# A change to a kernel

A Trainium2 kernel in raw Bass. Each change is traced through the code before it is run; then its result is given, and at the end why.

## The reference

~~~python
import numpy as np
import jax
import jax.numpy as jnp
def _softmax(x, axis=-1):
    return jax.nn.softmax(x, axis=axis)
def _gelu(x):
    return jax.nn.gelu(x, approximate=True)
def _silu(x):
    return jax.nn.silu(x)
def _sigmoid(x):
    return jax.nn.sigmoid(x)
def _layernorm(x, axis=-1, eps=1e-05):
    m = jnp.mean(x, axis=axis, keepdims=True)
    v = jnp.var(x, axis=axis, keepdims=True)
    return (x - m) / jnp.sqrt(v + eps)
def _scatter_add(tgt, idx, src, axis=0):
    return tgt.at[idx].add(src)
def _segment_sum(src, seg, n):
    return jax.ops.segment_sum(src, seg, n)
kernel_name = 'mk_gnn_resnorm_d2_gnn_r8_6c278c'
def setup_inputs(seed: int=0):
    np.random.seed(seed)
    _w = jnp.asarray
    def _rec_inputs():
        import jax
        import jax.numpy as jnp
        _gk = jax.random.key(seed)
        x = -0.0002117 + 1 * jax.random.normal(jax.random.fold_in(_gk, 1), (6250, 512), jnp.float32)
        _s = jax.random.randint(jax.random.fold_in(_gk, 2), (50000,), 0, 6250, jnp.int32)
        _d = jax.random.randint(jax.random.fold_in(_gk, 3), (50000,), 0, 6250, jnp.int32)
        _loop = jnp.arange(6250, dtype=jnp.int32)
        src = jnp.concatenate([_s, _d, _loop])
        dst = jnp.concatenate([_d, _s, _loop])
        _o = jnp.argsort(dst, stable=True)
        src = src[_o]
        dst = dst[_o]
        return (x, src, dst)
    x, src, dst = _rec_inputs()
    def _L0_gnn_setup():
        import jax, jax.numpy as jnp
        import numpy as np
        N_NODES = 6250
        N_EDGES = 50000
        D = 512
        SELF_LOOP_W = 2.0
        def _gcn_layer(x, W, b, src, dst, n_nodes):
            h = x @ W
            ones = jnp.ones(src.shape[0], dtype=h.dtype)
            deg = jax.ops.segment_sum(ones, dst, num_segments=n_nodes) + SELF_LOOP_W
            dinv = jnp.where(deg > 0, jax.lax.rsqrt(deg), 0.0)
            norm = dinv[src] * dinv[dst]
            msgs = h[src] * norm[:, None]
            agg = jax.ops.segment_sum(msgs, dst, num_segments=n_nodes)
            agg = agg + h * (SELF_LOOP_W * dinv * dinv)[:, None]
            return agg + b
        key = jax.random.key(seed)
        k0, k1, k2, k3 = jax.random.split(key, 4)
        t_rep = jax.random.normal(k0, (N_NODES, D), dtype=jnp.float32)
        edge_index = jax.random.randint(k1, (2, N_EDGES), 0, N_NODES, dtype=jnp.int64)
        W1 = jax.random.normal(k2, (D, D), dtype=jnp.float32) / np.sqrt(D).astype(np.float32)
        b1 = jnp.zeros((D,), jnp.float32)
        W2 = jax.random.normal(k3, (D, D), dtype=jnp.float32) / np.sqrt(D).astype(np.float32)
        b2 = jnp.zeros((D,), jnp.float32)
        return {'t_rep': t_rep, 'edge_index': edge_index, 'W1': W1, 'b1': b1, 'W2': W2, 'b2': b2}
    _L0_gnn_all = _L0_gnn_setup()
    _L0_gnn_in = {k: v for k, v in _L0_gnn_all.items() if k in ('W1', 'b1', 'W2', 'b2')}
    del _L0_gnn_all
    def _L1_gnn_setup():
        import jax, jax.numpy as jnp
        import numpy as np
        N_NODES = 6250
        key = jax.random.key(seed)
        ks = jax.random.split(key, 5)
        d_in, d_out = (512, 512)
        n_edges = 100000
        x = jax.random.normal(ks[0], (N_NODES, d_in), dtype=jnp.float32)
        edge_index = jax.random.randint(ks[1], (2, n_edges), 0, N_NODES, dtype=jnp.int64)
        s = 1.0 / np.sqrt(d_in)
        W_l = jax.random.uniform(ks[2], (d_out, d_in), dtype=jnp.float32, minval=-s, maxval=s)
        b_l = jax.random.uniform(ks[3], (d_out,), dtype=jnp.float32, minval=-s, maxval=s)
        W_r = jax.random.uniform(ks[4], (d_out, d_in), dtype=jnp.float32, minval=-s, maxval=s)
        return {'x': x, 'edge_index': edge_index, 'W_l': W_l, 'b_l': b_l, 'W_r': W_r}
    _L1_gnn_all = _L1_gnn_setup()
    _L1_gnn_in = {k: v for k, v in _L1_gnn_all.items() if k in ('W_l', 'b_l', 'W_r')}
    del _L1_gnn_all
    return {'x': x, 'src': src, 'dst': dst, 'L0_gnn_W1': _L0_gnn_in['W1'], 'L0_gnn_b1': _L0_gnn_in['b1'], 'L0_gnn_W2': _L0_gnn_in['W2'], 'L0_gnn_b2': _L0_gnn_in['b2'], 'L1_gnn_W_l': _L1_gnn_in['W_l'], 'L1_gnn_b_l': _L1_gnn_in['b_l'], 'L1_gnn_W_r': _L1_gnn_in['W_r']}
def reference(x, src, dst, L0_gnn_W1, L0_gnn_b1, L0_gnn_W2, L0_gnn_b2, L1_gnn_W_l, L1_gnn_b_l, L1_gnn_W_r):
    import jax
    import jax.numpy as jnp
    def _L0_gnn_ref(t_rep, edge_index, W1, b1, W2, b2):
        import jax, jax.numpy as jnp
        import numpy as np
        N_NODES = 6250
        N_EDGES = 50000
        D = 512
        SELF_LOOP_W = 2.0
        def _gcn_layer(x, W, b, src, dst, n_nodes):
            h = x @ W
            ones = jnp.ones(src.shape[0], dtype=h.dtype)
            deg = jax.ops.segment_sum(ones, dst, num_segments=n_nodes) + SELF_LOOP_W
            dinv = jnp.where(deg > 0, jax.lax.rsqrt(deg), 0.0)
            norm = dinv[src] * dinv[dst]
            msgs = h[src] * norm[:, None]
            agg = jax.ops.segment_sum(msgs, dst, num_segments=n_nodes)
            agg = agg + h * (SELF_LOOP_W * dinv * dinv)[:, None]
            return agg + b
        src, dst = (edge_index[0], edge_index[1])
        x = _gcn_layer(t_rep, W1, b1, src, dst, N_NODES)
        x = jax.nn.relu(x)
        x = _gcn_layer(x, W2, b2, src, dst, N_NODES)
        x = jax.nn.relu(x)
        return x
    def _L1_gnn_ref(x, edge_index, W_l, b_l, W_r):
        import jax, jax.numpy as jnp
        import numpy as np
        N_NODES = 6250
        x_l = x @ W_l.T + b_l
        src, dst = (edge_index[0], edge_index[1])
        agg = jax.ops.segment_sum(x_l[src], dst, num_segments=N_NODES)
        deg = jax.ops.segment_sum(jnp.ones_like(src, dtype=x.dtype), dst, num_segments=N_NODES)
        out_l = agg / jnp.maximum(deg, 1.0)[:, None]
        out_r = x @ W_r.T
        return out_l + out_r
    edge_index = jnp.stack([src, dst])
    x = _layernorm(x + _L0_gnn_ref(x, edge_index, L0_gnn_W1, L0_gnn_b1, L0_gnn_W2, L0_gnn_b2), axis=-1)
    x = _layernorm(x + _L1_gnn_ref(x, edge_index, L1_gnn_W_l, L1_gnn_b_l, L1_gnn_W_r), axis=-1)
    return x
_drawn_inputs = setup_inputs
def setup_inputs(seed=0):
    import zlib
    import numpy as np
    out = dict(_drawn_inputs(seed))
    spreads = {'L0_gnn_b1': (0.0, 0.1), 'L0_gnn_b2': (0.0, 0.1)}
    factors = {'L1_gnn_b_l': 2.739}
    for name, (base, spread) in spreads.items():
        noise = np.random.default_rng([zlib.crc32(name.encode()), seed]).standard_normal(out[name].shape)
        drawn = base * np.exp(spread * noise) if base else spread * noise
        out[name] = jnp.asarray(drawn.astype(out[name].dtype))
    for name, factor in factors.items():
        out[name] = (out[name] * factor).astype(out[name].dtype)
    return out
~~~

## The kernel

This version passes the check below. Parts that the changes do not touch are left out, as marked.

~~~python
from contextlib import ExitStack
import concourse.bass as bass
from concourse import mybir
P = 128
D = 512
KD = D // P
CHUNKS = 4
GROUP = CHUNKS * P
SLOTS = 4
BODY = SLOTS * CHUNKS
SPLIT = 4
LAG = 2
MINE = 4
STAGE = 26
EPS = 1e-5
SELF_LOOP_W = 2.0
def gnn_program(nc, n_nodes, x, src, dst, dst_groups, w1, b1, w2, b2, wl, bl, wr, out):
    fp32 = mybir.dt.float32
    fp32r = mybir.dt.float32r
    bf16 = mybir.dt.bfloat16
    i32 = mybir.dt.int32
    ALU = mybir.AluOpType
    ACT = mybir.ActivationFunctionType
    AX = mybir.AxisListType
    TILES = -(-n_nodes // P)
    ROWS = TILES * P
    GROUPS = dst_groups.shape[0]
    BODIES = GROUPS // SLOTS
    COLS = GROUPS * CHUNKS
    HALVES = -(-GROUPS // P)
    GROWS = GROUPS // HALVES
    LAST = TILES - 1
    assert GROWS * HALVES == GROUPS and BODIES * SLOTS == GROUPS and TILES >= 6
    table = [nc.dram_tensor(f"table{n}", (ROWS, D), fp32, kind="Internal").ap() for n in range(3)]
    raw_dram = nc.dram_tensor("raw_ranges", (2, GROUPS), i32, kind="Internal").ap()
    range_dram = nc.dram_tensor("ranges_dram", (1, 2 * GROUPS + 1), i32, kind="Internal").ap()
    ctx = ExitStack()
    with ctx:
        def sb(name, shape, dt):
            return ctx.enter_context(nc.sbuf_tensor(name, shape, dt))
        def pb(name, shape, dt=fp32):
            return ctx.enter_context(nc.psum_tensor(name, shape, dt))
        def sem(name):
            return ctx.enter_context(nc.semaphore(name))
        mine = sb("mine", [P, MINE, D], fp32)
        stage = sb("stage", [P, STAGE, D], fp32)
# ... lines 47 to 54 left out
        agg_sb = sb("agg_sb", [P, D], fp32)
        aggT = sb("aggT", [P, D], fp32)
        pair = sb("pair", [P, 2, D], fp32)
        z = sb("z", [P, MINE, D], fp32)
        dst_rel = sb("dst_rel", [P, COLS], fp32)
        src_slot = sb("src_slot", [P, SLOTS, CHUNKS], i32)
        window = sb("window", [P, 2 * P], bf16)
        ident = sb("ident", [P, P], fp32)
        twice = sb("twice", [P, P], fp32)
        zeros = sb("zeros", [P, P], bf16)
# ... lines 65 to 67 left out
        rmean = sb("rmean", [P, TILES], fp32)
        share = sb("share", [P, TILES], fp32)
        stats = sb("stats", [P, 6], fp32)
# ... lines 71 to 88 left out
        node_hot = [early(BODY * P, bf16, 2).rearrange("p (c n) -> p c n", c=BODY) for _ in range(2)]
        tile_hot = [early(BODY * TILES, bf16, 2).rearrange("p (c n) -> p c n", c=BODY) for _ in range(2)]
        assert at[0] <= SLOTS * CHUNKS * D
        z_flat = z[:, :, :].rearrange("p a f -> p (a f)")
        raw_i = z_flat[0:1, 0:2 * GROUPS].bitcast(i32)
        raw_f = z_flat[0:1, 2 * GROUPS:4 * GROUPS]
        assert 4 * GROUPS <= MINE * D
        group_range = pair[:, 0, 0:2 * HALVES].bitcast(i32).rearrange("p (m a) -> p m a", m=2)
        range_i = pair[:, 1, 0:2 * HALVES].bitcast(i32).rearrange("p (m a) -> p m a", m=2)
        masked_f = agg_sb[0:1, 0:2 * GROUPS + 1] if 2 * GROUPS + 1 <= D else None
        masked_i = aggT[0:1, 0:2 * GROUPS + 1].bitcast(i32)
        steps_f = bias[0:1, 0:GROUPS]
        steps_g = bias[0:1, GROUPS:2 * GROUPS]
        worst = std[0:1, 0:1]
        worst2 = std[0:1, 1:2]
        keep = rstd[0:1, 0:1]
        lo_all = agg_sb[:, 0:GROUPS + 1]
        lo_raw = aggT[:, 0:GROUPS + 1].bitcast(i32)
        agg_ps = pb("agg_ps", [P, 2, D])
        turn_ps = pb("turn_ps", [P, D])
        turn2_ps = pb("turn2_ps", [P, D])
        prod_ps = pb("prod_ps", [P, 2, D])
        count_ps = pb("count_ps", [P, TILES])
        consts_made = sem("consts_made")
        edges_loaded = sem("edges_loaded")
        group_rows_loaded = sem("group_rows_loaded")
# ... lines 115 to 127 left out
        counted = sem("counted")
# ... lines 129 to 131 left out
        x_stored = sem("x_stored")
# ... lines 133 to 136 left out
        table_stored = [sem(f"table_stored{n}") for n in range(4)]
# ... lines 138 to 145 left out
        agg_taken = [sem(f"agg_taken{n}") for n in range(3)]
        own_taken = sem("own_taken")
        mine_loaded = [sem(f"mine_loaded{n}") for n in range(3)]
# ... lines 149 to 161 left out
        stored_to = [table[1], table[2], out]
        def passes_of(eng):
            return eng.value_load(ranges[0:1, 2 * GROUPS:2 * GROUPS + 1], min_val=1, max_val=TILES)
        def stand_alone(eng):
            eng.sem_inc(passed, 1)
        def as_tile(eng, value):
            tile = eng.alloc_register(f"tile{len(tiles)}")
            tiles.append(tile)
            eng.reg_mov(tile, value)
            return eng.snap(tile, min_val=0, max_val=LAST)
        def lo_of(eng, g, r):
            return as_tile(eng, eng.value_load(ranges[0:1, bass.ds(g, 1)], min_val=0, max_val=LAST) + r)
        def hi_of(eng, g, r):
            return as_tile(eng, eng.value_load(ranges[0:1, bass.ds(GROUPS + g, 1)], min_val=0, max_val=LAST) + r)
        def next_tile(eng, t):
            return as_tile(eng, t + 1)
        def back(eng, t, k):
            if isinstance(t, int):
                return t - k
            tile = eng.alloc_register(f"tile{len(tiles)}")
            tiles.append(tile)
            eng.reg_alu(tile, eng.snap(t - k), 0, ALU.max)
            return eng.snap(tile, min_val=0, max_val=LAST)
        in_rows = rows_flat.rearrange("p (t f) -> p t f", f=D)
        pieces = []
        for a0, a1, place, shift in ((0, STAGE, stage, 0), (STAGE, STAGE + 16, in_rows, STAGE),
                                     (STAGE + 16, 2 * STAGE, stage, STAGE + 16)):
            a1 = min(a1, TILES)
            for a in range(a0, a1, 7):
                b = min(a + 7, a1)
                pieces.append((a, b, place[:, a - shift:b - shift, :], place is in_rows, a0 > STAGE))
        assert len(pieces) <= 9 and TILES <= STAGE + 16 + 7
        def load_piece(eng, n):
            a, b, place, _, _ = pieces[n]
            eng.dma_start(place, x[a * P:b * P, :].rearrange("(t p) f -> p t f", p=P)).then_inc(x_loaded[n], 16)
        block = ctx.enter_context(nc.Block())
        @block.sync
        def _(sp):
# ... lines 200 to 225 left out
                    load_piece(sp, n)
            for n, (_, _, _, _, again) in enumerate(pieces):
                if again:
                    sp.wait_ge(x_stored, 16)
                    load_piece(sp, n)
            sp.wait_ge(ranges_loaded, 16)
            passes = passes_of(sp)
# ... lines 233 to 253 left out
        def _(pool):
            pool.iota(window[:, :], pattern=[[1, 2 * P]], base=0, channel_multiplier=0,
                      allow_small_or_imprecise_dtypes=True).then_inc(consts_made, 1)
            pool.memset(zeros[:, :], 0.0).then_inc(consts_made, 1)
            pool.memset(eps[:, :], EPS).then_inc(consts_made, 1)
            pool.memset(ident[:, :], 0.0).then_inc(consts_made, 1)
            pool.memset(twice[:, :], 0.0).then_inc(consts_made, 1)
            pool.wait_ge(consts_made, 5)
            for m, v in ((ident, 1.0), (twice, SELF_LOOP_W)):
                pool.affine_select(out=m[:, :], in_=m[:, :], compare_op=ALU.not_equal, fill=v, base=0,
                                   pattern=[[-1, P]], channel_multiplier=1).then_inc(consts_made, 1)
            pool.wait_ge(ranges_loaded, 16)
            passes = passes_of(pool)
            for layer in range(3):
                if layer == 0:
                    pool.wait_ge(x_stored, 16)
                pool.wait_ge(table_stored[layer], 16 * (len(pieces) - 1 if layer == 0 else TILES + MINE))
                base = pool.snap(passes * (layer * BODIES))
                with pool.Fori(0, passes) as r:
                    with pool.Fori(0, BODIES) as i:
                        n = pool.snap(base + r * BODIES + i)
                        for s in range(SLOTS):
                            pool.wait_ge(src_loaded[s], n * 16 + 16)
                            pool.wait_ge(lo_made, n * SLOTS + (s + 1))
                            stand_alone(pool)
                            for c in range(CHUNKS):
                                pool.indirect_dma_start(
                                    rows[:, s, c * D:(c + 1) * D], None, table[layer],
                                    bass.IndirectOffsetOnAxis(ap=src_slot[:, s, c:c + 1], axis=0))\
                                    .then_inc(gathered[s], 16)
        @block.scalar
        def _(act):
# ... lines 286 to 288 left out
            for n, (a, b, place, _, _) in enumerate(pieces):
                act.wait_ge(scaled, n + 1)
                act.dma_start(table[0][a * P:b * P, :].rearrange("(t p) f -> p t f", p=P), place)\
                   .then_inc(table_stored[0] if n else x_stored, 16)
            act.wait_ge(ranges_loaded, 16)
            passes = passes_of(act)
            seen = act.alloc_register("act_seen")
            for layer in range(3):
                normed = layer > 0
                def take_sums(t):
                    act.wait_ge(turned[layer], t + 1)
                    if layer == 2:
                        act.wait_ge(mine_loaded[layer], t * 16 + 16)
                        act.activation(pair[:, 0, :], mine[:, bass.ds(t % MINE, 1), :], ACT.Copy).then_inc(own_taken, 1)
                    act.wait_ge(agg_done[layer], t + 1)
                    act.activation(agg_sb[:, :], agg_ps[:, bass.ds(t % 2, 1), :], ACT.Identity,
                                   scale=scale_of[layer][:, bass.ds(t, 1)]).then_inc(agg_taken[layer], 1)
                def take_turned(k):
                    act.wait_ge(turned[layer], k + 2)
                    if layer == 2:
                        act.activation(pair[:, 1, :], turn2_ps[:, :], ACT.Copy)
                    act.activation(aggT[:, :], turn_ps[:, :], ACT.Copy).then_inc(aggT_made[layer], 1)
# ... lines 311 to 314 left out
                def load_x(k):
                    act.wait_ge(pair_free, k + 1)
                    act.dma_start(pair[:, bass.ds(k % 2, 1), :], x[bass.ds(k * P, P), :]).then_inc(pair_loaded, 16)
                def load_mine(k):
                    act.wait_ge(mine_loaded[layer], k * 16)
                    if layer == 2:
                        act.wait_ge(mine_free, k + 1)
                    act.dma_start(mine[:, bass.ds(k % MINE, 1), :], table[layer][bass.ds(k * P, P), :])\
                       .then_inc(mine_loaded[layer], 16)
                def store(k):
                    act.wait_ge(own_made[layer], k + 1)
                    act.wait_ge(table_stored[layer + 1], k * 16 + 16 * MINE)
                    act.dma_start(stored_to[layer][bass.ds(k * P, P), :], z[:, bass.ds(k % MINE, 1), :])\
                       .then_inc(table_stored[layer + 1], 16)
                def step(t):
                    take_sums(t)
                    load_mine(next_tile(act, t))
                    with act.If(t > 0):
                        take_turned(back(act, t, 1))
                    act.nop()
                    if layer == 1:
                        with act.If(t > 1):
                            k = back(act, t, 1)
                            act.wait_ge(pair_loaded, k * 16)
                            load_x(k)
                        act.nop()
                    if normed:
                        with act.If(t > 2):
                            take_root(back(act, t, 3))
                        act.nop()
                        with act.If(t > 4):
                            store(back(act, t, 5))
                        act.nop()
                    else:
                        with act.If(t > 2):
                            store(back(act, t, 3))
                        act.nop()
                if layer == 1:
                    act.dma_start(pair[:, 0, :], x[0:P, :]).then_inc(pair_loaded, 16)
                if layer == 0:
                    act.wait_ge(x_stored, 16)
                act.wait_ge(table_stored[layer], 16 * (len(pieces) - 1 if layer == 0 else TILES + MINE))
                act.dma_start(mine[:, 0, :], table[layer][0:P, :]).then_inc(mine_loaded[layer], 16)
                act.reg_mov(seen, 0)
                base = act.snap(passes * (layer * BODIES * SLOTS))
                before = [act.alloc_register(f"act_before{layer}_{s}") for s in range(SLOTS)]
                for s in range(SLOTS):
                    act.reg_mov(before[s], 0)
                with act.Fori(0, passes) as r:
                    with act.Fori(0, BODIES) as i:
                        n = act.snap(base + (r * BODIES + i) * SLOTS)
                        m = act.snap((passes * (layer * BODIES) + r * BODIES + i + 1) * (16 * CHUNKS))
                        for s in range(SLOTS):
                            act.wait_ge(split_free, n + (s + 1))
                            act.wait_ge(gathered[s], m)
                            act.activation(part_hi[:, s % SPLIT, :], rows[:, s, :], ACT.Copy).then_inc(hi_made, 1)
                            done = act.snap(before[(s - LAG) % SLOTS], min_val=0, max_val=LAST)
                            first = act.snap(seen, min_val=0, max_val=LAST)
                            with act.If(done > first):
                                with act.Fori(first, done) as t:
# ... lines 375 to 380 left out
                        step(as_tile(act, t))
                act.nop()
                t = LAST
                take_sums(t)
                take_turned(back(act, t, 1))
                if layer == 1:
                    act.wait_ge(pair_loaded, 16 * (t - 1))
                    load_x(back(act, t, 1))
# ... lines 389 to 400 left out
                else:
                    for k in range(t - 3, t + 1):
                        store(k)
            act.wait_ge(table_stored[3], 16 * (TILES + MINE))
        @block.vector
        def _(dve):
            chain = [0]
            def link(ins):
                chain[0] += 1
                ins.then_inc(dve_chain, 1)
                dve.wait_ge(dve_chain, chain[0])
# ... lines 412 to 443 left out
            link(dve.tensor_reduce(worst2, steps_g[:, 0:GROUPS - 1], AX.X, ALU.max))
            link(dve.tensor_scalar(worst, worst, 1.0, None, ALU.subtract))
            link(dve.tensor_tensor(worst, worst, worst2, ALU.max))
            link(dve.tensor_scalar(keep, worst, 1.0, None, ALU.is_lt))
            link(dve.tensor_scalar(masked_f[:, 0:2 * GROUPS], raw_f, keep, None, ALU.mult))
            link(dve.tensor_scalar(masked_f[:, 2 * GROUPS:2 * GROUPS + 1], keep, -float(TILES - 1), float(TILES),
                                   ALU.mult, ALU.add))
            dve.tensor_copy(masked_i, masked_f).then_inc(masked_made, 1)
            dve.wait_ge(counted, 1)
            link(dve.tensor_copy(rmean[:, :], count_ps[:, :]))
            dve.tensor_scalar(degree[:, :], rmean[:, :], SELF_LOOP_W, None, ALU.add).then_inc(degree_made, 1)
            link(dve.tensor_scalar(dinv[:, :], rmean[:, :], 1.0, None, ALU.max))
            link(dve.tensor_copy(share[:, :], rmean[:, :]))
# ... lines 457 to 482 left out
            for layer in range(3):
                def chained(ins):
                    ins.then_inc(linked, 1)
                    v = dve.snap(dve.snap(links) + 1)
                    dve.reg_mov(links, v)
                    dve.wait_ge(linked, v)
                    stand_alone(dve)
                def take_product(k):
                    dve.wait_ge(prod_done[layer], k + 1)
                    dve.wait_ge(table_stored[layer + 1], k * 16 + 16)
                    zk = z[:, bass.ds(k % MINE, 1), :]
                    pk = prod_ps[:, bass.ds(k % 2, 1), :]
                    bk = bias[:, :].rearrange("p (o f) -> p o f", o=1)
                    if layer < 2:
                        ins = dve.tensor_tensor(zk, pk, bk, ALU.add)
                    else:
                        ins = dve.scalar_tensor_tensor(out=zk, in0=bk, scalar=share[:, bass.ds(k, 1)], in1=pk,
                                                       op0=ALU.mult, op1=ALU.add)
                    ins.then_inc(prod_free[layer], 1)
                    dve.wait_ge(prod_free[layer], k + 3)
                def finish_first(k):
                    take_product(k)
                    zk = z[:, bass.ds(k % MINE, 1), :]
                    dve.tensor_scalar(zk, zk, 0.0,
                                      dinv[:, bass.ds(k, 1)], ALU.max, ALU.mult).then_inc(own_made[layer], 1)
                def take_stats(k):
                    take_product(k)
                    zk = z[:, bass.ds(k % MINE, 1), :]
                    if layer == 1:
                        dve.wait_ge(pair_loaded, k * 16 + 16)
                        ins = dve.scalar_tensor_tensor(out=zk, in0=zk, scalar=0.0, in1=pair[:, bass.ds(k % 2, 1), :],
                                                       op0=ALU.max, op1=ALU.add)
                        ins.then_inc(pair_free, 1)
                        dve.wait_ge(pair_free, k + 3)
                        stand_alone(dve)
                    else:
                        dve.tensor_tensor(zk, zk, mine[:, bass.ds(k % MINE, 1), :], ALU.add).then_inc(mine_free, 1)
                        dve.wait_ge(mine_free, k + (1 + MINE))
                        stand_alone(dve)
                    chained(dve.bn_stats(stats[:, :], z[:, bass.ds(k % MINE, 1), :]))
                    chained(dve.bn_aggr(moment[:, :], stats[:, :]))
                    dve.tensor_copy(moments[:, bass.ds(k % 2, 1), :], moment[:, :]).then_inc(stats_made[layer], 1)
                def norm(k):
                    dve.wait_ge(std_made[layer], k + 1)
                    chained(dve.reciprocal(rstd[:, bass.ds(k % 2, 1)], std[:, bass.ds(k % 2, 1)]))
                    zk = z[:, bass.ds(k % MINE, 1), :]
                    dve.tensor_scalar(zk, zk,
                                      moments[:, bass.ds(k % 2, 1), 0:1], rstd[:, bass.ds(k % 2, 1)],
                                      ALU.subtract, ALU.mult).then_inc(own_made[layer], 1)
                def step(t):
                    if layer == 0:
                        with dve.If(t > 1):
                            finish_first(back(dve, t, 2))
                        dve.nop()
                    else:
                        with dve.If(t > 3):
                            norm(back(dve, t, 4))
                        dve.nop()
                        with dve.If(t > 1):
                            take_stats(back(dve, t, 2))
                        dve.nop()
# ... lines 544 to 549 left out
                with dve.Fori(0, passes) as r:
                    with dve.Fori(0, BODIES) as i:
                        n = dve.snap(base + (r * BODIES + i) * SLOTS)
                        for s in range(SLOTS):
# ... lines 554 to 569 left out
                            dve.wait_ge(hi_made, n + (s + 1))
                            dve.tensor_tensor(part_lo[:, s % SPLIT, :], rows[:, s, :], part_hi[:, s % SPLIT, :],
                                              ALU.subtract).then_inc(lo_made, 1)
                            done = dve.snap(before[(s - LAG) % SLOTS], min_val=0, max_val=LAST)
                            first = dve.snap(seen, min_val=0, max_val=LAST)
                            with dve.If(done > first):
                                with dve.Fori(first, done) as t:
# ... lines 577 to 601 left out
        def _(pe):
# ... lines 603 to 608 left out
            pe.sem_inc(mine_free, MINE)
            for layer in range(3):
                pe.sem_inc(turned[layer], 1)
                pe.sem_inc(prod_free[layer], 2)
                pe.sem_inc(table_stored[layer + 1], 16 * MINE)
            pe.matmul(count_ps[:, :], zeros[:, :], zeros[:, 0:TILES], start=True, stop=False)
            with pe.Fori(0, BODIES // 2) as i:
                for s in range(2):
                    pe.wait_ge(node_hot_made, i * 2 + (s + 1))
                    pe.wait_ge(tile_hot_made, i * 2 + (s + 1))
                    for c in range(BODY):
                        last = pe.matmul(count_ps[:, :], node_hot[s][:, c, :], tile_hot[s][:, c, :], start=False, stop=False)
                    last.then_inc(hots_counted, 1)
            pe.matmul(count_ps[:, :], zeros[:, :], zeros[:, 0:TILES], start=False, stop=True).then_inc(counted, 1)
            pe.wait_ge(ranges_loaded, 16)
            passes = passes_of(pe)
            cur = pe.alloc_register("pe_cur")
            met_two = pe.alloc_register("pe_met_two")
            pe.reg_mov(met_two, 0)
            for layer in range(3):
                weight = [weight_a, weight_b, weight_a][layer]
                def multiply(k):
                    pe.wait_ge(aggT_made[layer], k + 1)
                    pe.wait_ge(prod_free[layer], k + 1)
                    to = prod_ps[:, bass.ds(k % 2, 1), :]
                    for j in range(KD):
                        last = pe.matmul(to, aggT[:, j * P:(j + 1) * P], weight[:, j, :], start=(j == 0),
                                         stop=(j == KD - 1 and layer < 2))
                    if layer == 2:
                        for j in range(KD):
                            last = pe.matmul(to, pair[:, 1, j * P:(j + 1) * P], weight_b[:, j, :], start=False,
                                             stop=(j == KD - 1))
                    last.then_inc(prod_done[layer], 1)
                def turn(k):
                    pe.wait_ge(agg_taken[layer], k + 1)
                    if layer == 2:
                        pe.wait_ge(own_taken, k + 1)
                        for j in range(KD):
                            pe.transpose(turn2_ps[:, j * P:(j + 1) * P], pair[:, 0, j * P:(j + 1) * P], ident[:, :])
                    for j in range(KD):
                        last = pe.transpose(turn_ps[:, j * P:(j + 1) * P], agg_sb[:, j * P:(j + 1) * P], ident[:, :])
                    last.then_inc(turned[layer], 1)
                def close(t):
                    to = agg_ps[:, bass.ds(t % 2, 1), :]
                    if layer < 2:
                        pe.wait_ge(mine_loaded[layer], t * 16 + 16)
                        last = pe.matmul(to, twice[:, :], mine[:, bass.ds(t % MINE, 1), :], start=False, stop=True)
                    else:
                        last = pe.matmul(to, zeros[:, :], wide_zeros, start=False, stop=True)
                    last.then_inc(agg_done[layer], 1)
                def open_next(t):
                    pe.matmul(agg_ps[:, bass.ds((t + 1) % 2, 1), :], zeros[:, :], wide_zeros, start=True, stop=False)
                def finish(t):
                    with pe.If(t > 1):
                        multiply(back(pe, t, 2))
                    pe.nop()
                    with pe.If(t > 0):
                        turn(back(pe, t, 1))
                    pe.nop()
                    close(t)
                    open_next(t)
                def add_chunks(t, q, hots, chunks):
                    to = agg_ps[:, bass.ds(t % 2, 1), :]
                    for c in chunks:
                        hot = hots[:, c, :]
                        pe.matmul(to, hot, part_hi[:, q, c * D:(c + 1) * D], start=False, stop=False)
                        last = pe.matmul(to, hot, part_lo[:, q, c * D:(c + 1) * D], start=False, stop=False)
                    return last
                pe.wait_ge(weights_loaded[layer], 32 if layer == 2 else 16)
                open_next(-1)
                pe.reg_mov(cur, 0)
                base = pe.snap(passes * (layer * BODIES * SLOTS))
                with pe.Fori(0, passes) as r:
                    with pe.Fori(0, BODIES) as i:
                        n = pe.snap(base + (r * BODIES + i) * SLOTS)
                        for s in range(SLOTS):
# ... lines 685 to 696 left out
                            with pe.If(hi > lo):
# ... lines 698 to 702 left out
                                last = add_chunks(hi, q, onehot_next, range(CHUNKS))
                                last.then_inc(split_free, 1)
                            with pe.Else():
                                add_chunks(lo, q, onehot[:, q], range(CHUNKS - 1, CHUNKS)).then_inc(split_free, 1)
                            pe.reg_mov(cur, hi)
                first = pe.snap(cur, min_val=0, max_val=LAST)
                with pe.If(first < LAST):
                    with pe.Fori(first, LAST) as t:
                        finish(as_tile(pe, t))
                pe.nop()
                multiply(LAST - 2)
                turn(LAST - 1)
                close(LAST)
                multiply(LAST - 1)
                turn(LAST)
                multiply(LAST)
def kernel(x, src, dst, L0_gnn_W1, L0_gnn_b1, L0_gnn_W2, L0_gnn_b2, L1_gnn_W_l, L1_gnn_b_l, L1_gnn_W_r):
# ... lines 720 to 723 left out
    n_nodes, n_edges = x.shape[0], src.shape[0]
# ... lines 725 to 746 left out
    args = [nc.dram_tensor(k, v.shape, mybir.dt.from_np(v.dtype), kind="ExternalInput").ap() for k, v in arrays.items()]
    out = nc.dram_tensor("y_rows", (tiles * P, D), mybir.dt.float32, kind="ExternalOutput").ap()
# ... lines 749 to 752 left out
~~~

## The check

Each version is built for the chip and then run in the instruction-level simulator with its race detector on. The run must end, and the outputs must be finite and agree with the reference within bounds. A version can fail by a data race, a semaphore race, a deadlock, NaN or inf, wrong values, a read of memory that it has not written, or a refusal by the build. The simulator fills memory that was never written with NaN and refuses most reads of bytes that still belong to an earlier tile.

## Change 1, to the kernel above

~~~diff
--- before.py
+++ after.py
@@ -8,10 +8,11 @@
 GROUP = CHUNKS * P
 SLOTS = 4
 BODY = SLOTS * CHUNKS
-SPLIT = 4
-LAG = 2
-MINE = 4
-STAGE = 26
+SPLIT = SLOTS
+SUMS = 4
+MINE = 8
+RES = 4
+STAGE = 21
 EPS = 1e-5
 SELF_LOOP_W = 2.0
 def gnn_program(nc, n_nodes, x, src, dst, dst_groups, w1, b1, w2, b2, wl, bl, wr, out):
@@ -30,6 +31,7 @@
     HALVES = -(-GROUPS // P)
     GROWS = GROUPS // HALVES
     LAST = TILES - 1
+    assert n_nodes % P and GROUPS > 2 * SLOTS
     assert GROWS * HALVES == GROUPS and BODIES * SLOTS == GROUPS and TILES >= 6
     table = [nc.dram_tensor(f"table{n}", (ROWS, D), fp32, kind="Internal").ap() for n in range(3)]
     raw_dram = nc.dram_tensor("raw_ranges", (2, GROUPS), i32, kind="Internal").ap()
@@ -55,7 +57,7 @@
         agg_sb = sb("agg_sb", [P, D], fp32)
         aggT = sb("aggT", [P, D], fp32)
         pair = sb("pair", [P, 2, D], fp32)
-        z = sb("z", [P, MINE, D], fp32)
+        z = sb("z", [P, RES, D], fp32)
         dst_rel = sb("dst_rel", [P, COLS], fp32)
         src_slot = sb("src_slot", [P, SLOTS, CHUNKS], i32)
         window = sb("window", [P, 2 * P], bf16)
@@ -92,7 +94,7 @@
         z_flat = z[:, :, :].rearrange("p a f -> p (a f)")
         raw_i = z_flat[0:1, 0:2 * GROUPS].bitcast(i32)
         raw_f = z_flat[0:1, 2 * GROUPS:4 * GROUPS]
-        assert 4 * GROUPS <= MINE * D
+        assert 4 * GROUPS <= RES * D
         group_range = pair[:, 0, 0:2 * HALVES].bitcast(i32).rearrange("p (m a) -> p m a", m=2)
         range_i = pair[:, 1, 0:2 * HALVES].bitcast(i32).rearrange("p (m a) -> p m a", m=2)
         masked_f = agg_sb[0:1, 0:2 * GROUPS + 1] if 2 * GROUPS + 1 <= D else None
@@ -104,11 +106,11 @@
         keep = rstd[0:1, 0:1]
         lo_all = agg_sb[:, 0:GROUPS + 1]
         lo_raw = aggT[:, 0:GROUPS + 1].bitcast(i32)
-        agg_ps = pb("agg_ps", [P, 2, D])
+        agg_ps = pb("agg_ps", [P, SUMS, D])
         turn_ps = pb("turn_ps", [P, D])
         turn2_ps = pb("turn2_ps", [P, D])
         prod_ps = pb("prod_ps", [P, 2, D])
-        count_ps = pb("count_ps", [P, TILES])
+        count_ps = turn2_ps[:, 0:TILES]
         consts_made = sem("consts_made")
         edges_loaded = sem("edges_loaded")
         group_rows_loaded = sem("group_rows_loaded")
@@ -173,8 +175,8 @@
             return as_tile(eng, eng.value_load(ranges[0:1, bass.ds(g, 1)], min_val=0, max_val=LAST) + r)
         def hi_of(eng, g, r):
             return as_tile(eng, eng.value_load(ranges[0:1, bass.ds(GROUPS + g, 1)], min_val=0, max_val=LAST) + r)
-        def next_tile(eng, t):
-            return as_tile(eng, t + 1)
+        def ahead(eng, t, k):
+            return as_tile(eng, t + k)
         def back(eng, t, k):
             if isinstance(t, int):
                 return t - k
@@ -185,12 +187,13 @@
         in_rows = rows_flat.rearrange("p (t f) -> p t f", f=D)
         pieces = []
         for a0, a1, place, shift in ((0, STAGE, stage, 0), (STAGE, STAGE + 16, in_rows, STAGE),
-                                     (STAGE + 16, 2 * STAGE, stage, STAGE + 16)):
+                                     (STAGE + 16, TILES, stage, STAGE + 16)):
             a1 = min(a1, TILES)
             for a in range(a0, a1, 7):
                 b = min(a + 7, a1)
                 pieces.append((a, b, place[:, a - shift:b - shift, :], place is in_rows, a0 > STAGE))
-        assert len(pieces) <= 9 and TILES <= STAGE + 16 + 7
+        FIRST = min(2, len(pieces))
+        assert len(pieces) <= 9 and TILES <= STAGE + 16 + 14 <= 2 * STAGE + 16
         def load_piece(eng, n):
             a, b, place, _, _ = pieces[n]
             eng.dma_start(place, x[a * P:b * P, :].rearrange("(t p) f -> p t f", p=P)).then_inc(x_loaded[n], 16)
@@ -226,7 +229,7 @@
                     load_piece(sp, n)
             for n, (_, _, _, _, again) in enumerate(pieces):
                 if again:
-                    sp.wait_ge(x_stored, 16)
+                    sp.wait_ge(x_stored, 32)
                     load_piece(sp, n)
             sp.wait_ge(ranges_loaded, 16)
             passes = passes_of(sp)
@@ -266,8 +269,8 @@
             passes = passes_of(pool)
             for layer in range(3):
                 if layer == 0:
-                    pool.wait_ge(x_stored, 16)
-                pool.wait_ge(table_stored[layer], 16 * (len(pieces) - 1 if layer == 0 else TILES + MINE))
+                    pool.wait_ge(x_stored, 16 * FIRST)
+                pool.wait_ge(table_stored[layer], 16 * (len(pieces) - FIRST if layer == 0 else TILES + RES))
                 base = pool.snap(passes * (layer * BODIES))
                 with pool.Fori(0, passes) as r:
                     with pool.Fori(0, BODIES) as i:
@@ -289,7 +292,7 @@
             for n, (a, b, place, _, _) in enumerate(pieces):
                 act.wait_ge(scaled, n + 1)
                 act.dma_start(table[0][a * P:b * P, :].rearrange("(t p) f -> p t f", p=P), place)\
-                   .then_inc(table_stored[0] if n else x_stored, 16)
+                   .then_inc(x_stored if n < FIRST else table_stored[0], 16)
             act.wait_ge(ranges_loaded, 16)
             passes = passes_of(act)
             seen = act.alloc_register("act_seen")
@@ -301,7 +304,7 @@
                         act.wait_ge(mine_loaded[layer], t * 16 + 16)
                         act.activation(pair[:, 0, :], mine[:, bass.ds(t % MINE, 1), :], ACT.Copy).then_inc(own_taken, 1)
                     act.wait_ge(agg_done[layer], t + 1)
-                    act.activation(agg_sb[:, :], agg_ps[:, bass.ds(t % 2, 1), :], ACT.Identity,
+                    act.activation(agg_sb[:, :], agg_ps[:, bass.ds(t % SUMS, 1), :], ACT.Identity,
                                    scale=scale_of[layer][:, bass.ds(t, 1)]).then_inc(agg_taken[layer], 1)
                 def take_turned(k):
                     act.wait_ge(turned[layer], k + 2)
@@ -323,14 +326,16 @@
                        .then_inc(mine_loaded[layer], 16)
                 def store(k):
                     act.wait_ge(own_made[layer], k + 1)
-                    act.wait_ge(table_stored[layer + 1], k * 16 + 16 * MINE)
-                    act.dma_start(stored_to[layer][bass.ds(k * P, P), :], z[:, bass.ds(k % MINE, 1), :])\
+                    act.wait_ge(table_stored[layer + 1], k * 16 + 16 * RES)
+                    act.dma_start(stored_to[layer][bass.ds(k * P, P), :], z[:, bass.ds(k % RES, 1), :])\
                        .then_inc(table_stored[layer + 1], 16)
                 def step(t):
-                    take_sums(t)
-                    load_mine(next_tile(act, t))
                     with act.If(t > 0):
                         take_turned(back(act, t, 1))
+                    act.nop()
+                    take_sums(t)
+                    with act.If(t < LAST - 1):
+                        load_mine(ahead(act, t, 2))
                     act.nop()
                     if layer == 1:
                         with act.If(t > 1):
@@ -352,9 +357,11 @@
                 if layer == 1:
                     act.dma_start(pair[:, 0, :], x[0:P, :]).then_inc(pair_loaded, 16)
                 if layer == 0:
-                    act.wait_ge(x_stored, 16)
-                act.wait_ge(table_stored[layer], 16 * (len(pieces) - 1 if layer == 0 else TILES + MINE))
+                    act.wait_ge(x_stored, 16 * FIRST)
+                act.wait_ge(table_stored[layer], 16 * (len(pieces) - FIRST if layer == 0 else TILES + RES))
                 act.dma_start(mine[:, 0, :], table[layer][0:P, :]).then_inc(mine_loaded[layer], 16)
+                act.wait_ge(mine_loaded[layer], 16)
+                act.dma_start(mine[:, 1, :], table[layer][P:2 * P, :]).then_inc(mine_loaded[layer], 16)
                 act.reg_mov(seen, 0)
                 base = act.snap(passes * (layer * BODIES * SLOTS))
                 before = [act.alloc_register(f"act_before{layer}_{s}") for s in range(SLOTS)]
@@ -368,7 +375,7 @@
                             act.wait_ge(split_free, n + (s + 1))
                             act.wait_ge(gathered[s], m)
                             act.activation(part_hi[:, s % SPLIT, :], rows[:, s, :], ACT.Copy).then_inc(hi_made, 1)
-                            done = act.snap(before[(s - LAG) % SLOTS], min_val=0, max_val=LAST)
+                            done = act.snap(before[s], min_val=0, max_val=LAST)
                             first = act.snap(seen, min_val=0, max_val=LAST)
                             with act.If(done > first):
                                 with act.Fori(first, done) as t:
@@ -381,8 +388,8 @@
                         step(as_tile(act, t))
                 act.nop()
                 t = LAST
+                take_turned(t - 1)
                 take_sums(t)
-                take_turned(back(act, t, 1))
                 if layer == 1:
                     act.wait_ge(pair_loaded, 16 * (t - 1))
                     load_x(back(act, t, 1))
@@ -401,7 +408,7 @@
                 else:
                     for k in range(t - 3, t + 1):
                         store(k)
-            act.wait_ge(table_stored[3], 16 * (TILES + MINE))
+            act.wait_ge(table_stored[3], 16 * (TILES + RES))
         @block.vector
         def _(dve):
             chain = [0]
@@ -444,13 +451,24 @@
             link(dve.tensor_reduce(worst2, steps_g[:, 0:GROUPS - 1], AX.X, ALU.max))
             link(dve.tensor_scalar(worst, worst, 1.0, None, ALU.subtract))
             link(dve.tensor_tensor(worst, worst, worst2, ALU.max))
+            link(dve.tensor_reduce(worst2, steps_g[:, 0:GROUPS - 1], AX.X, ALU.min))
+            link(dve.tensor_scalar(worst2, worst2, -1.0, -1.0, ALU.mult, ALU.add))
+            link(dve.tensor_tensor(worst, worst, worst2, ALU.max))
+            reach = SLOTS + 1
+            link(dve.tensor_tensor(steps_f[:, 0:GROUPS - reach], hi_f[:, reach:GROUPS], hi_f[:, 0:GROUPS - reach],
+                                   ALU.subtract))
+            link(dve.tensor_reduce(worst2, steps_f[:, 0:GROUPS - reach], AX.X, ALU.max))
+            link(dve.tensor_tensor(worst2, worst2, hi_f[:, reach - 1:reach], ALU.max))
+            link(dve.tensor_scalar(worst2, worst2, 3.0, None, ALU.subtract))
+            link(dve.tensor_tensor(worst, worst, worst2, ALU.max))
+            link(dve.tensor_tensor(worst, worst, lo_f[:, 0:1], ALU.max))
             link(dve.tensor_scalar(keep, worst, 1.0, None, ALU.is_lt))
             link(dve.tensor_scalar(masked_f[:, 0:2 * GROUPS], raw_f, keep, None, ALU.mult))
             link(dve.tensor_scalar(masked_f[:, 2 * GROUPS:2 * GROUPS + 1], keep, -float(TILES - 1), float(TILES),
                                    ALU.mult, ALU.add))
             dve.tensor_copy(masked_i, masked_f).then_inc(masked_made, 1)
             dve.wait_ge(counted, 1)
-            link(dve.tensor_copy(rmean[:, :], count_ps[:, :]))
+            link(dve.tensor_copy(rmean[:, :], count_ps))
             dve.tensor_scalar(degree[:, :], rmean[:, :], SELF_LOOP_W, None, ALU.add).then_inc(degree_made, 1)
             link(dve.tensor_scalar(dinv[:, :], rmean[:, :], 1.0, None, ALU.max))
             link(dve.tensor_copy(share[:, :], rmean[:, :]))
@@ -490,7 +508,7 @@
                 def take_product(k):
                     dve.wait_ge(prod_done[layer], k + 1)
                     dve.wait_ge(table_stored[layer + 1], k * 16 + 16)
-                    zk = z[:, bass.ds(k % MINE, 1), :]
+                    zk = z[:, bass.ds(k % RES, 1), :]
                     pk = prod_ps[:, bass.ds(k % 2, 1), :]
                     bk = bias[:, :].rearrange("p (o f) -> p o f", o=1)
                     if layer < 2:
@@ -502,12 +520,12 @@
                     dve.wait_ge(prod_free[layer], k + 3)
                 def finish_first(k):
                     take_product(k)
-                    zk = z[:, bass.ds(k % MINE, 1), :]
+                    zk = z[:, bass.ds(k % RES, 1), :]
                     dve.tensor_scalar(zk, zk, 0.0,
                                       dinv[:, bass.ds(k, 1)], ALU.max, ALU.mult).then_inc(own_made[layer], 1)
                 def take_stats(k):
                     take_product(k)
-                    zk = z[:, bass.ds(k % MINE, 1), :]
+                    zk = z[:, bass.ds(k % RES, 1), :]
                     if layer == 1:
                         dve.wait_ge(pair_loaded, k * 16 + 16)
                         ins = dve.scalar_tensor_tensor(out=zk, in0=zk, scalar=0.0, in1=pair[:, bass.ds(k % 2, 1), :],
@@ -519,13 +537,13 @@
                         dve.tensor_tensor(zk, zk, mine[:, bass.ds(k % MINE, 1), :], ALU.add).then_inc(mine_free, 1)
                         dve.wait_ge(mine_free, k + (1 + MINE))
                         stand_alone(dve)
-                    chained(dve.bn_stats(stats[:, :], z[:, bass.ds(k % MINE, 1), :]))
+                    chained(dve.bn_stats(stats[:, :], z[:, bass.ds(k % RES, 1), :]))
                     chained(dve.bn_aggr(moment[:, :], stats[:, :]))
                     dve.tensor_copy(moments[:, bass.ds(k % 2, 1), :], moment[:, :]).then_inc(stats_made[layer], 1)
                 def norm(k):
                     dve.wait_ge(std_made[layer], k + 1)
                     chained(dve.reciprocal(rstd[:, bass.ds(k % 2, 1)], std[:, bass.ds(k % 2, 1)]))
-                    zk = z[:, bass.ds(k % MINE, 1), :]
+                    zk = z[:, bass.ds(k % RES, 1), :]
                     dve.tensor_scalar(zk, zk,
                                       moments[:, bass.ds(k % 2, 1), 0:1], rstd[:, bass.ds(k % 2, 1)],
                                       ALU.subtract, ALU.mult).then_inc(own_made[layer], 1)
@@ -570,7 +588,7 @@
                             dve.wait_ge(hi_made, n + (s + 1))
                             dve.tensor_tensor(part_lo[:, s % SPLIT, :], rows[:, s, :], part_hi[:, s % SPLIT, :],
                                               ALU.subtract).then_inc(lo_made, 1)
-                            done = dve.snap(before[(s - LAG) % SLOTS], min_val=0, max_val=LAST)
+                            done = dve.snap(before[s], min_val=0, max_val=LAST)
                             first = dve.snap(seen, min_val=0, max_val=LAST)
                             with dve.If(done > first):
                                 with dve.Fori(first, done) as t:
@@ -609,20 +627,22 @@
             pe.sem_inc(mine_free, MINE)
             for layer in range(3):
                 pe.sem_inc(turned[layer], 1)
+                pe.sem_inc(agg_taken[layer], SUMS - 1)
                 pe.sem_inc(prod_free[layer], 2)
-                pe.sem_inc(table_stored[layer + 1], 16 * MINE)
-            pe.matmul(count_ps[:, :], zeros[:, :], zeros[:, 0:TILES], start=True, stop=False)
+                pe.sem_inc(table_stored[layer + 1], 16 * RES)
+            pe.matmul(count_ps, zeros[:, :], zeros[:, 0:TILES], start=True, stop=False)
             with pe.Fori(0, BODIES // 2) as i:
                 for s in range(2):
                     pe.wait_ge(node_hot_made, i * 2 + (s + 1))
                     pe.wait_ge(tile_hot_made, i * 2 + (s + 1))
                     for c in range(BODY):
-                        last = pe.matmul(count_ps[:, :], node_hot[s][:, c, :], tile_hot[s][:, c, :], start=False, stop=False)
+                        last = pe.matmul(count_ps, node_hot[s][:, c, :], tile_hot[s][:, c, :], start=False, stop=False)
                     last.then_inc(hots_counted, 1)
-            pe.matmul(count_ps[:, :], zeros[:, :], zeros[:, 0:TILES], start=False, stop=True).then_inc(counted, 1)
+            pe.matmul(count_ps, zeros[:, :], zeros[:, 0:TILES], start=False, stop=True).then_inc(counted, 1)
             pe.wait_ge(ranges_loaded, 16)
             passes = passes_of(pe)
             cur = pe.alloc_register("pe_cur")
+            seen = pe.alloc_register("pe_seen")
             met_two = pe.alloc_register("pe_met_two")
             pe.reg_mov(met_two, 0)
             for layer in range(3):
@@ -640,7 +660,7 @@
                                              stop=(j == KD - 1))
                     last.then_inc(prod_done[layer], 1)
                 def turn(k):
-                    pe.wait_ge(agg_taken[layer], k + 1)
+                    pe.wait_ge(agg_taken[layer], k + SUMS)
                     if layer == 2:
                         pe.wait_ge(own_taken, k + 1)
                         for j in range(KD):
@@ -649,7 +669,7 @@
                         last = pe.transpose(turn_ps[:, j * P:(j + 1) * P], agg_sb[:, j * P:(j + 1) * P], ident[:, :])
                     last.then_inc(turned[layer], 1)
                 def close(t):
-                    to = agg_ps[:, bass.ds(t % 2, 1), :]
+                    to = agg_ps[:, bass.ds(t % SUMS, 1), :]
                     if layer < 2:
                         pe.wait_ge(mine_loaded[layer], t * 16 + 16)
                         last = pe.matmul(to, twice[:, :], mine[:, bass.ds(t % MINE, 1), :], start=False, stop=True)
@@ -657,18 +677,20 @@
                         last = pe.matmul(to, zeros[:, :], wide_zeros, start=False, stop=True)
                     last.then_inc(agg_done[layer], 1)
                 def open_next(t):
-                    pe.matmul(agg_ps[:, bass.ds((t + 1) % 2, 1), :], zeros[:, :], wide_zeros, start=True, stop=False)
+                    if not isinstance(t, int):
+                        pe.wait_ge(agg_taken[layer], t + 1)
+                    bank = (t + 1) % SUMS
+                    pe.matmul(agg_ps[:, bass.ds(bank, 1), :], zeros[:, :], wide_zeros, start=True, stop=False)
                 def finish(t):
-                    with pe.If(t > 1):
-                        multiply(back(pe, t, 2))
-                    pe.nop()
-                    with pe.If(t > 0):
-                        turn(back(pe, t, 1))
-                    pe.nop()
                     close(t)
                     open_next(t)
+                def step(t):
+                    with pe.If(t > 0):
+                        multiply(back(pe, t, 1))
+                    pe.nop()
+                    turn(t)
                 def add_chunks(t, q, hots, chunks):
-                    to = agg_ps[:, bass.ds(t % 2, 1), :]
+                    to = agg_ps[:, bass.ds(t % SUMS, 1), :]
                     for c in chunks:
                         hot = hots[:, c, :]
                         pe.matmul(to, hot, part_hi[:, q, c * D:(c + 1) * D], start=False, stop=False)
@@ -677,6 +699,10 @@
                 pe.wait_ge(weights_loaded[layer], 32 if layer == 2 else 16)
                 open_next(-1)
                 pe.reg_mov(cur, 0)
+                pe.reg_mov(seen, 0)
+                before = [pe.alloc_register(f"pe_before{layer}_{s}") for s in range(SLOTS)]
+                for s in range(SLOTS):
+                    pe.reg_mov(before[s], 0)
                 base = pe.snap(passes * (layer * BODIES * SLOTS))
                 with pe.Fori(0, passes) as r:
                     with pe.Fori(0, BODIES) as i:
@@ -705,14 +731,19 @@
                             with pe.Else():
                                 add_chunks(lo, q, onehot[:, q], range(CHUNKS - 1, CHUNKS)).then_inc(split_free, 1)
                             pe.reg_mov(cur, hi)
-                first = pe.snap(cur, min_val=0, max_val=LAST)
+                            done = pe.snap(before[s], min_val=0, max_val=LAST)
+                            first = pe.snap(seen, min_val=0, max_val=LAST)
+                            with pe.If(done > first):
+                                with pe.Fori(first, done) as t:
+                                    step(as_tile(pe, t))
+                                pe.reg_mov(seen, done)
+                            pe.reg_mov(before[s], hi)
+                close(LAST)
+                first = pe.snap(seen, min_val=0, max_val=LAST)
                 with pe.If(first < LAST):
                     with pe.Fori(first, LAST) as t:
-                        finish(as_tile(pe, t))
+                        step(as_tile(pe, t))
                 pe.nop()
-                multiply(LAST - 2)
-                turn(LAST - 1)
-                close(LAST)
                 multiply(LAST - 1)
                 turn(LAST)
                 multiply(LAST)
~~~

### Trace

1. Hunks in order.
 - Constants: SPLIT 4 (as before), SUMS 4, MINE 4 to 8, RES 4, STAGE 26 to 21.
 - New assert on n_nodes and GROUPS.
 - z takes RES slots.
 - agg_ps goes from 2 to 4 banks; count_ps becomes a slice of turn2_ps.
 - `ahead` replaces `next_tile`.
 - Pieces: new bounds. x_stored now counts two pieces.
 - ACT: agg bank t % SUMS, store on RES, step turns before it sums, mine is loaded two ahead, a second load opens each layer, and steps lag by `before[s]`.
 - DVE: more keep tests, RES ring, same lag.
 - PE: agg_taken starts at 3, open_next waits, finish splits into finish and step, new registers, new tail.

2. Space. PSUM: 4 + 1 + 1 + 2 = 8 banks of 2 KiB, and count_ps adds none, so the PSUM is exactly full. SBUF: mine +8 KiB, stage -10 KiB, z 4 slots as before, a net loss of 2 KiB per partition. It fits.

3. Pieces. TILES = 49. Pieces are 0-7, 7-14, 14-21, 21-28, 28-35, 35-37, 37-44, 44-49, so eight. The assert holds: 49 <= 51 <= 58. Pieces 6 and 7 reuse stage rows 0-7 and 7-12, the places of pieces 0 and 1. Those two raise x_stored to 32, and `sp.wait_ge(x_stored, 32)` is the full sum, so neither DMA can be mistaken for the other. The other six give 96 = 16 * (8 - 2). ACT and Pool wait for both sums. The sp lines that load the rows pieces are left out.

4. Does count_ps in turn2_ps collide? Counting ends with `counted`; DVE copies count_ps to rmean after it. turn2_ps is written only in layer 2's turn, after own_taken, after layers that needed dinv. Ordered. No other printed line reads count_ps, and its start=True clears only its own bank.

5. Ring of four sums. agg_taken starts at 3. finish(t) waits `agg_taken >= t + 1`, so t - 2 real takes: tiles 0..t-3. It then opens bank (t+1) % 4, last held by tile t-3. Trips: t=0 wait 1, met by the 3; t=3 wait 4, tile 0 taken, bank 0; t=47 wait 48, tile 44 taken, bank 0. turn(k) waits k + 4, so tile k is taken. Across layers, open_next(-1) opens bank 0, held by tile 48; the previous turn(48) waited for 52, all taken. PE's own increment precedes its waits, and only ACT adds after it, so no wait has two ways to be met.

6. Ring of eight mine tiles. Loads 0 and 1 open the layer with a wait of 16 between; step t loads t+2 after mine_loaded reaches (t+2)*16. t=0 waits 32, t=46 waits 768 for load 48; t=47 is stopped by `t < LAST - 1`. Slot reuse in layers 0 and 1: load t+2 replaces tile t-6, whose close preceded agg_done t+1. Layer 2: mine_free starts at 8; load k waits k+1, so tiles up to k-8 are added by DVE. DVE's own wait k + 9 agrees.

7. turn_ps, aggT, agg_sb and pair. PE's step is multiply(t-1), then turn(t). turn(t) overwrites turn_ps after multiply(t-1) waited aggT_made t, so take_turned(t-1) has read it. ACT writes aggT and pair[1] for tile k after turned k+2, which is turn(k), and PE issues that after multiply(k-1). The Trainium skill's TensorE page says matmuls start and complete in program order, so the old reads are over. agg_sb and pair[0] are rewritten after turned t+1, i.e. turn(t-1). Closed.

8. Deadlock, the real question: PE closes tile t at once in group g, but its steps lag. Inside group g PE has finished steps below hi(g-5). ACT's step u needs turn(u-1), so ACT can get through step hi(g-5), loading mine hi(g-5)+2. PE needs mine hi(g)-1. So hi(g) - hi(g-5) <= 3 is needed. The new test is `reach = SLOTS + 1`, difference minus 3, kept below 1: exactly <= 3; hi(4) <= 3 covers the start. ACT may go to group g+3 before it blocks, where it steps below hi(g-1), so it reaches that step where hi(g-1) > hi(g-5). Its split_free starting value is not printed; a value of 4 is what slot reuse implies. On these inputs, about 2170 edges per tile against 2560 per five groups, the difference is far below 3.

9. Other cycles. DVE step t needs prod_done for t-2, from PE step t-1, reached by the end of group g, which needs DVE's lo_made of g, given before the step. PE multiply(t-1) needs prod_free of t-3: DVE step t-1. take_product's store wait is for tile t-6, made by ACT step t-1. load_x(t-1) needs take_stats(t-3), DVE step t-1. norm(t-4) needs the root from ACT step t-1 (take_root is left out). All point backwards.

10. Tail. `close(LAST)` now comes before the last steps and needs mine 48, from ACT step 46. That needs turn(45), so hi(G-5) >= 46. G = 208 groups (106250 edges over 512, rounded up); the last tile has 106 nodes, about 1800 edges plus padding, about four groups, so hi(G-5) is 47 or 48. Closed for these inputs. The removed tail that finished tiles from cur to LAST matters only if the last hi is below 48; self loops put node 6249 in tile 48. PE then does step(47) = multiply(46), turn(47), and the rest. ACT does take_turned(47) before take_sums(48), matching.

11. New keep arithmetic. steps_f is overwritten after its reduce, every op linked; the operands are fp32 on partition 0. lo_f and hi_f are defined in left-out lines. The min test passes for a smallest step of 0: -0 - 1 = -1. lo_f[0] is 0 as the self loop of node 0 exists. If keep were 0, 49 passes run with hi constant in each, and GROUPS > 8 keeps the reach.

12. Registers: PE gains twelve `before` registers and step tiles, the pattern ACT already carries. Leftover uses of MINE as a z index: none printed; every z, store and table_stored line took RES.

13. Weighing. No fault found. The riskiest new access is close(t) running ahead of the lagging steps, with mine and the bank for t+1; the mine_loaded wait plus the reach test close it, and `pe.wait_ge(agg_taken[layer], t + 1)` closes the bank. The left-out lines of the register handling and the group body hold the remaining doubt. The forecast is a pass.

Verdict before the run: it passes the check (chance of passing: 77 in 100).

### Result

The version passed the check.

## Why change 1 passed

A near version produced NaN or inf:

~~~text
NonfiniteError: table0 has 5632 nan elements, 8.59375% of the runs that the gather moves
~~~

From that version to this one:

~~~diff
--- before.py
+++ after.py
@@ -188,5 +188,5 @@
         pieces = []
         for a0, a1, place, shift in ((0, STAGE, stage, 0), (STAGE, STAGE + 16, in_rows, STAGE),
-                                     (STAGE + 16, 2 * STAGE, stage, STAGE + 16)):
+                                     (STAGE + 16, TILES, stage, STAGE + 16)):
             a1 = min(a1, TILES)
             for a in range(a0, a1, 7):
~~~

The place where the change could most easily have broken is the cover of all 49 tiles by `pieces`. With `STAGE = 21` the three ranges start at 0, 21 and 37. The line `(STAGE + 16, TILES, stage, STAGE + 16)` carries the third to 49, giving eight pieces that end in 37-44 and 44-49.

The near version differs only there: `2 * STAGE` is 42, so `min(a1, TILES)` ends the third range at 42. That leaves seven pieces, and tiles 42 to 48 are neither loaded nor stored to `table[0]`. The gather is not held back, because the wait on `len(pieces) - FIRST` shrinks with the list. The gather then reads unwritten rows: 5632 elements are 11 rows of 512, and 8.59375% is 11 of 128, so a 128-row gather met 11 such rows.

In the kernel before the change the same expression was safe because `2 * STAGE` was 52, above 49. The assert does not test coverage: 49 <= 51 <= 58 holds in both versions. The deciding rule, that every table row must be written before it is gathered, comes from the check and the message; the bounds come from the code.

On a chip. No chip run of this version is shown, and a pass in the simulator leaves that open.

The trace in hindsight. The forecast was right. Step 3 decided the point that the near version tests: it listed eight pieces up to 44-49 and found 96 = 16 * (8 - 2), though it did not ask what the old bound `2 * STAGE` would give. Step 8 guessed a starting value for `split_free`; steps 3, 9 and 11 leaned on left-out lines for the rows loads, `take_root`, and `lo_f` and `hi_f`. The pass settles for the simulator that these do not fail on these inputs. The fallback with `keep` at 0 is not shown by this result.

To carry over. When a constant that sizes a staging buffer shrinks, recount every range bound derived from it against the full tile count, and check that an assert on capacity also proves coverage; waits counted from the same list will not show the missing pieces.
